# Attention context staging: store-completion counting for the three CT buffers, split by buffer set, with its consumers' waits

A Trainium2 kernel in raw Bass, reviewed for correctness before it was run.

## The reference

~~~python
import numpy as np
import jax
import jax.numpy as jnp
def _softmax(x, axis=-1):
    return jax.nn.softmax(x, axis=axis)
def _gelu(x):
    return jax.nn.gelu(x, approximate=True)
def _silu(x):
    return jax.nn.silu(x)
def _sigmoid(x):
    return jax.nn.sigmoid(x)
def _layernorm(x, axis=-1, eps=1e-05):
    m = jnp.mean(x, axis=axis, keepdims=True)
    v = jnp.var(x, axis=axis, keepdims=True)
    return (x - m) / jnp.sqrt(v + eps)
def _scatter_add(tgt, idx, src, axis=0):
    return tgt.at[idx].add(src)
def _segment_sum(src, seg, n):
    return jax.ops.segment_sum(src, seg, n)
kernel_name = 'mk_seq_preln_d2_jaxref_r8_4a1d2a'
def setup_inputs(seed: int=0):
    np.random.seed(seed)
    _w = jnp.asarray
    def _L0_attn_setup():
        import math
        import jax, jax.numpy as jnp
        import numpy as np
        NUM_HEADS = 16
        NUM_BUCKETS = 32
        def _relative_position_bucket(relative_position):
            num_buckets = NUM_BUCKETS
            n = jnp.maximum(-relative_position, 0)
            max_exact = num_buckets // 2
            is_small = n < max_exact
            n_safe = jnp.maximum(n, 1).astype(jnp.float32)
            val_if_large = max_exact + (jnp.log(n_safe / max_exact) / math.log(num_buckets / max_exact) * (num_buckets - max_exact)).astype(jnp.int32)
            val_if_large = jnp.minimum(val_if_large, num_buckets - 1)
            return jnp.where(is_small, n, val_if_large)
        key = jax.random.key(seed)
        ks = jax.random.split(key, 8)
        B, S, D = (2, 256, 128)
        s = 1.0 / math.sqrt(D)
        return {'hidden_states': jax.random.normal(ks[0], (B, S, D), jnp.float32), 'Wq': jax.random.normal(ks[1], (D, D), jnp.float32) * s, 'bq': jnp.zeros((D,), jnp.float32), 'Wk': jax.random.normal(ks[2], (D, D), jnp.float32) * s, 'bk': jnp.zeros((D,), jnp.float32), 'Wv': jax.random.normal(ks[3], (D, D), jnp.float32) * s, 'bv': jnp.zeros((D,), jnp.float32), 'rel_bias': jax.random.normal(ks[4], (NUM_BUCKETS, NUM_HEADS), jnp.float32) * 0.02}
    _L0_attn_in = _L0_attn_setup()
    def _L0_ffn_setup():
        import jax, jax.numpy as jnp
        import numpy as np
        DIM = 128
        def _reference_tuple_inner(x, W_r, W_k, W_v, mu_r, mu_k):
            B, T, C = x.shape
            x_prev = jnp.concatenate([jnp.zeros((B, 1, C), x.dtype), x[:, :-1, :]], axis=1)
            xr = mu_r * x + (1.0 - mu_r) * x_prev
            xk = mu_k * x + (1.0 - mu_k) * x_prev
            r = jax.nn.sigmoid(jnp.einsum('btc,dc->btd', xr, W_r))
            k = jnp.einsum('btc,dc->btd', xk, W_k)
            k_act = jnp.square(jax.nn.relu(k))
            out = r * jnp.einsum('btc,dc->btd', k_act, W_v)
            new_state = x[:, -1, :]
            return (out, new_state)
        key = jax.random.key(seed)
        ks = jax.random.split(key, 6)
        B, T, C = (8, 256, DIM)
        x = jax.random.normal(ks[0], (B, T, C), dtype=jnp.float32)
        s = 1.0 / np.sqrt(C)
        W_r = jax.random.uniform(ks[1], (C, C), jnp.float32, -s, s)
        W_k = jax.random.uniform(ks[2], (C, C), jnp.float32, -s, s)
        W_v = jax.random.uniform(ks[3], (C, C), jnp.float32, -s, s)
        mu_r = jax.random.uniform(ks[4], (C,), jnp.float32)
        mu_k = jax.random.uniform(ks[5], (C,), jnp.float32)
        return {'x': x, 'W_r': W_r, 'W_k': W_k, 'W_v': W_v, 'mu_r': mu_r, 'mu_k': mu_k}
    _L0_ffn_in = _L0_ffn_setup()
    def _L1_attn_setup():
        import jax, jax.numpy as jnp
        import numpy as np
        L, B, D, FF = (512, 4, 128, 512)
        EPS = 1e-05
        def layer_norm(x, w, b):
            mu = jnp.mean(x, axis=-1, keepdims=True)
            var = jnp.var(x, axis=-1, keepdims=True)
            return (x - mu) * jax.lax.rsqrt(var + EPS) * w + b
        def spiral_conv(h, lmlg, theta, last_conv_init):
            seq_len = h.shape[0]
            gamma = jnp.exp(-jnp.exp(lmlg))
            c = gamma * jnp.exp(1j * theta.astype(jnp.complex64))
            n = jnp.arange(seq_len)[:, None]
            filt = jnp.power(c[None, :], n)
            filt_fft = jnp.fft.fft(filt, n=2 * seq_len, axis=0)
            x_fft = jnp.fft.fft(h.astype(jnp.complex64), n=2 * seq_len, axis=0)
            conv = jnp.fft.ifft(filt_fft[:, None, :] * x_fft, axis=0)[:seq_len]
            last_conv = jax.lax.stop_gradient(jnp.broadcast_to(last_conv_init[None, :], (h.shape[1], h.shape[2]))).astype(jnp.complex64)
            conv_with_past = conv + last_conv[None, :, :] * filt[:, None, :] * c[None, None, :]
            return conv_with_past.real * h
        key = jax.random.key(seed)
        ks = jax.random.split(key, 10)
        return {'x': jax.random.normal(ks[0], (L, B, D), dtype=jnp.float32), 'lmlg': jax.random.normal(ks[1], (D,), dtype=jnp.float32), 'theta': jax.random.normal(ks[2], (D,), dtype=jnp.float32), 'last_conv_init': jax.random.normal(ks[3], (D,), dtype=jnp.float32), 'ln_w': jax.random.normal(ks[4], (D,), dtype=jnp.float32) * 0.1 + 1.0, 'ln_b': jax.random.normal(ks[5], (D,), dtype=jnp.float32) * 0.1, 'w1': jax.random.normal(ks[6], (D, FF), dtype=jnp.float32) / np.sqrt(D), 'b1': jax.random.normal(ks[7], (FF,), dtype=jnp.float32) * 0.02, 'w2': jax.random.normal(ks[8], (FF, D), dtype=jnp.float32) / np.sqrt(FF), 'b2': jax.random.normal(ks[9], (D,), dtype=jnp.float32) * 0.02}
    _L1_attn_in = _L1_attn_setup()
    def _L1_ffn_setup():
        import jax, jax.numpy as jnp
        import numpy as np
        DIM = 128
        HIDDEN = 352
        NUM_EXPERTS = 8
        TOP_K = 2
        BATCH, SEQ = (4, 256)
        key = jax.random.key(seed)
        ks = jax.random.split(key, 5)
        x = jax.random.normal(ks[0], (BATCH, SEQ, DIM), dtype=jnp.float32)
        gate_w = jax.random.normal(ks[1], (NUM_EXPERTS, DIM), dtype=jnp.float32) * 0.02
        w1 = jax.random.normal(ks[2], (NUM_EXPERTS, HIDDEN, DIM), dtype=jnp.float32) * 0.02
        w3 = jax.random.normal(ks[3], (NUM_EXPERTS, HIDDEN, DIM), dtype=jnp.float32) * 0.02
        w2 = jax.random.normal(ks[4], (NUM_EXPERTS, DIM, HIDDEN), dtype=jnp.float32) * 0.02
        return {'x': x, 'gate_w': gate_w, 'w1': w1, 'w3': w3, 'w2': w2}
    _L1_ffn_in = _L1_ffn_setup()
    _d = {'L0_attn_hidden_states': _L0_attn_in['hidden_states'], 'L0_attn_Wq': _L0_attn_in['Wq'], 'L0_attn_bq': _L0_attn_in['bq'], 'L0_attn_Wk': _L0_attn_in['Wk'], 'L0_attn_bk': _L0_attn_in['bk'], 'L0_attn_Wv': _L0_attn_in['Wv'], 'L0_attn_bv': _L0_attn_in['bv'], 'L0_attn_rel_bias': _L0_attn_in['rel_bias'], 'L0_ffn_W_r': _L0_ffn_in['W_r'], 'L0_ffn_W_k': _L0_ffn_in['W_k'], 'L0_ffn_W_v': _L0_ffn_in['W_v'], 'L0_ffn_mu_r': _L0_ffn_in['mu_r'], 'L0_ffn_mu_k': _L0_ffn_in['mu_k'], 'L1_attn_lmlg': _L1_attn_in['lmlg'], 'L1_attn_theta': _L1_attn_in['theta'], 'L1_attn_last_conv_init': _L1_attn_in['last_conv_init'], 'L1_attn_ln_w': _L1_attn_in['ln_w'], 'L1_attn_ln_b': _L1_attn_in['ln_b'], 'L1_attn_w1': _L1_attn_in['w1'], 'L1_attn_b1': _L1_attn_in['b1'], 'L1_attn_w2': _L1_attn_in['w2'], 'L1_attn_b2': _L1_attn_in['b2'], 'L1_ffn_gate_w': _L1_ffn_in['gate_w'], 'L1_ffn_w1': _L1_ffn_in['w1'], 'L1_ffn_w3': _L1_ffn_in['w3'], 'L1_ffn_w2': _L1_ffn_in['w2']}
    _x0 = _d['L0_attn_hidden_states']
    _d['L0_attn_hidden_states'] = jax.random.normal(jax.random.fold_in(jax.random.key(seed), 1), (2, 1024, 128), dtype=_x0.dtype)
    del _x0
    return _d
def reference(L0_attn_hidden_states, L0_attn_Wq, L0_attn_bq, L0_attn_Wk, L0_attn_bk, L0_attn_Wv, L0_attn_bv, L0_attn_rel_bias, L0_ffn_W_r, L0_ffn_W_k, L0_ffn_W_v, L0_ffn_mu_r, L0_ffn_mu_k, L1_attn_lmlg, L1_attn_theta, L1_attn_last_conv_init, L1_attn_ln_w, L1_attn_ln_b, L1_attn_w1, L1_attn_b1, L1_attn_w2, L1_attn_b2, L1_ffn_gate_w, L1_ffn_w1, L1_ffn_w3, L1_ffn_w2):
    def _L0_attn_ref(hidden_states, Wq, bq, Wk, bk, Wv, bv, rel_bias):
        import math
        import jax, jax.numpy as jnp
        import numpy as np
        NUM_HEADS = 16
        NUM_BUCKETS = 32
        def _relative_position_bucket(relative_position):
            num_buckets = NUM_BUCKETS
            n = jnp.maximum(-relative_position, 0)
            max_exact = num_buckets // 2
            is_small = n < max_exact
            n_safe = jnp.maximum(n, 1).astype(jnp.float32)
            val_if_large = max_exact + (jnp.log(n_safe / max_exact) / math.log(num_buckets / max_exact) * (num_buckets - max_exact)).astype(jnp.int32)
            val_if_large = jnp.minimum(val_if_large, num_buckets - 1)
            return jnp.where(is_small, n, val_if_large)
        B, S, D = hidden_states.shape
        H = NUM_HEADS
        dh = D // H
        q = (hidden_states @ Wq + bq).reshape(B, S, H, dh)
        k = (hidden_states @ Wk + bk).reshape(B, S, H, dh)
        v = (hidden_states @ Wv + bv).reshape(B, S, H, dh)
        scores = jnp.einsum('bqhd,bkhd->bhqk', q, k) / math.sqrt(dh)
        ctx_pos = jnp.arange(S)[:, None]
        mem_pos = jnp.arange(S)[None, :]
        buckets = _relative_position_bucket(mem_pos - ctx_pos)
        bias = rel_bias[buckets]
        bias = jnp.transpose(bias, (2, 0, 1))
        scores = scores + bias[None]
        attn = jax.nn.softmax(scores, axis=-1)
        context = jnp.einsum('bhqk,bkhd->bqhd', attn, v).reshape(B, S, D)
        return context
    def _L0_ffn_ref(x, W_r, W_k, W_v, mu_r, mu_k):
        import jax, jax.numpy as jnp
        import numpy as np
        DIM = 128
        def _reference_tuple_inner(x, W_r, W_k, W_v, mu_r, mu_k):
            B, T, C = x.shape
            x_prev = jnp.concatenate([jnp.zeros((B, 1, C), x.dtype), x[:, :-1, :]], axis=1)
            xr = mu_r * x + (1.0 - mu_r) * x_prev
            xk = mu_k * x + (1.0 - mu_k) * x_prev
            r = jax.nn.sigmoid(jnp.einsum('btc,dc->btd', xr, W_r))
            k = jnp.einsum('btc,dc->btd', xk, W_k)
            k_act = jnp.square(jax.nn.relu(k))
            out = r * jnp.einsum('btc,dc->btd', k_act, W_v)
            new_state = x[:, -1, :]
            return (out, new_state)
        return _reference_tuple_inner(x, W_r, W_k, W_v, mu_r, mu_k)[0]
    def _L1_attn_ref(x, lmlg, theta, last_conv_init, ln_w, ln_b, w1, b1, w2, b2):
        import jax, jax.numpy as jnp
        import numpy as np
        L, B, D, FF = (512, 4, 128, 512)
        EPS = 1e-05
        def layer_norm(x, w, b):
            mu = jnp.mean(x, axis=-1, keepdims=True)
            var = jnp.var(x, axis=-1, keepdims=True)
            return (x - mu) * jax.lax.rsqrt(var + EPS) * w + b
        def spiral_conv(h, lmlg, theta, last_conv_init):
            seq_len = h.shape[0]
            gamma = jnp.exp(-jnp.exp(lmlg))
            c = gamma * jnp.exp(1j * theta.astype(jnp.complex64))
            n = jnp.arange(seq_len)[:, None]
            filt = jnp.power(c[None, :], n)
            filt_fft = jnp.fft.fft(filt, n=2 * seq_len, axis=0)
            x_fft = jnp.fft.fft(h.astype(jnp.complex64), n=2 * seq_len, axis=0)
            conv = jnp.fft.ifft(filt_fft[:, None, :] * x_fft, axis=0)[:seq_len]
            last_conv = jax.lax.stop_gradient(jnp.broadcast_to(last_conv_init[None, :], (h.shape[1], h.shape[2]))).astype(jnp.complex64)
            conv_with_past = conv + last_conv[None, :, :] * filt[:, None, :] * c[None, None, :]
            return conv_with_past.real * h
        h = layer_norm(x, ln_w, ln_b)
        x = spiral_conv(h, lmlg, theta, last_conv_init) + x
        h = layer_norm(x, ln_w, ln_b)
        h = jax.nn.silu(h @ w1 + b1) @ w2 + b2
        return x + h
    def _L1_ffn_ref(x, gate_w, w1, w3, w2):
        import jax, jax.numpy as jnp
        import numpy as np
        DIM = 128
        HIDDEN = 352
        NUM_EXPERTS = 8
        TOP_K = 2
        BATCH, SEQ = (4, 256)
        orig_shape = x.shape
        xf = x.reshape(-1, x.shape[-1])
        T = xf.shape[0]
        E, K = (gate_w.shape[0], TOP_K)
        scores = jax.nn.softmax(xf @ gate_w.T, axis=-1)
        expert_weights, expert_indices = jax.lax.top_k(scores, K)
        expert_weights = expert_weights / jnp.sum(expert_weights, axis=-1, keepdims=True)
        x_rep = jnp.repeat(xf, K, axis=0)
        flat_idx = expert_indices.reshape(-1)
        y = jnp.zeros_like(x_rep)
        for e in range(E):
            m = (flat_idx == e)[:, None]
            xe = jnp.where(m, x_rep, 0.0)
            h = jax.nn.silu(xe @ w1[e].T) * (xe @ w3[e].T)
            out = h @ w2[e].T
            y = y + jnp.where(m, out, 0.0)
        y = jnp.sum(y.reshape(T, K, -1) * expert_weights[..., None], axis=1)
        return y.reshape(orig_shape)
    x = L0_attn_hidden_states
    x = x + _L0_attn_ref(_layernorm(x, axis=-1), L0_attn_Wq, L0_attn_bq, L0_attn_Wk, L0_attn_bk, L0_attn_Wv, L0_attn_bv, L0_attn_rel_bias)
    x = x + _L0_ffn_ref(_layernorm(x, axis=-1), L0_ffn_W_r, L0_ffn_W_k, L0_ffn_W_v, L0_ffn_mu_r, L0_ffn_mu_k)
    x = x + _L1_attn_ref(_layernorm(x, axis=-1), L1_attn_lmlg, L1_attn_theta, L1_attn_last_conv_init, L1_attn_ln_w, L1_attn_ln_b, L1_attn_w1, L1_attn_b1, L1_attn_w2, L1_attn_b2)
    x = x + _L1_ffn_ref(_layernorm(x, axis=-1), L1_ffn_gate_w, L1_ffn_w1, L1_ffn_w3, L1_ffn_w2)
    return x
_drawn_inputs = setup_inputs
def setup_inputs(seed=0):
    import zlib
    import numpy as np
    out = dict(_drawn_inputs(seed))
    spreads = {'L0_attn_bq': (0.0, 0.774), 'L0_attn_bk': (0.0, 0.8), 'L0_attn_bv': (0.0, 0.1)}
    factors = {'L0_attn_rel_bias': 8.0,
     'L0_ffn_W_r': 2.864,
     'L0_ffn_mu_r': 5.726,
     'L1_attn_b1': 8.0,
     'L1_attn_b2': 6.997,
     'L1_ffn_gate_w': 8.0,
     'L1_ffn_w1': 8.0,
     'L1_ffn_w3': 8.0,
     'L1_ffn_w2': 8.0}
    for name, (base, spread) in spreads.items():
        noise = np.random.default_rng([zlib.crc32(name.encode()), seed]).standard_normal(out[name].shape)
        drawn = base * np.exp(spread * noise) if base else spread * noise
        out[name] = jnp.asarray(drawn.astype(out[name].dtype))
    for name, factor in factors.items():
        out[name] = (out[name] * factor).astype(out[name].dtype)
    return out
~~~

## The kernel before

This version failed with a semaphore race:

~~~text
SemaphoreRace: Activation (I-858) waits for semaphore $148 ctx_out >= 192, which can be met by SP (I-232) (incremented it to 144), SP (I-237) (incremented it to 160), SP (I-242) (incremented it to 176), SP (I-247) (incremented it to 192) and also by SP (I-400) (incremented it to 272), SP (I-405) (incremented it to 288), SP (I-410) (incremented it to 304), SP (I-415) (incremented it to 320): on hardware the wait may pass after either.
~~~

Parts that the change does not touch are left out, as marked.

~~~python
import concourse.bass as bass
from concourse import mybir
from concourse.alu_op_type import AluOpType as ALU
from contextlib import ExitStack
import numpy as np
F32 = mybir.dt.float32
F32R = mybir.dt.float32r
U32 = mybir.dt.uint32
ACT = mybir.ActivationFunctionType
AX = mybir.AxisListType
B, S, D = 2, 1024, 128
H = 16
DH = D // H
NB = 32
NBLK = S // 128
PAIRS = B * H // 2
BAND = 32
EPS = 1e-5
DIAG, EDGE, STEP = 0, 256, 416
WCOLS = 544
ROW_STEP = 32
ROW_MAX = 46
ROWS = 48
VW = DH + 1
def buckets(n):
    n = np.maximum(n, 0)
    large = 16 + (np.log(np.maximum(n, 1).astype(np.float32) / np.float32(16)) / np.float32(np.log(2.0))
                  * np.float32(16)).astype(np.int32)
    return np.where(n < 16, n, np.minimum(large, NB - 1))
def bias_selectors():
    sel = np.zeros((NB, WCOLS), np.float32)
    for at, distances, base in ((DIAG, range(-127, 128), 0), (EDGE, range(1, 160), NB - 1), (STEP, [BAND] * 128, 0)):
        for c, n in enumerate(distances):
            sel[buckets(np.array(n)), at + c] += 1
            sel[base, at + c] -= 1
    return sel
def step_rows():
    rows = np.zeros((16, 2 * S + 2), np.float32)
    keys, queries, part = rows[:, :S], rows[:, S:2 * S], rows[:, 2 * S:]
    for r in range(1, NBLK):
        keys[2 * (r - 1):2 * r, :128 * r] = 1
        queries[2 * (r - 1):2 * r, 128 * r:128 * r + 128] = 1
    keys[14:16] = 1
    part[0:14:2, 0] = 1
    part[1:14:2, 1] = 1
    return rows
class Pair:
    def __init__(self, turn, r):
        self.turn, self.r = turn, r
        self.set = r % 3
        self.use = r // 3 + turn
    def __add__(self, n):
        return Pair(self.turn, self.r + n)
    @property
    def n(self):
        return self.turn * 3 + self.r
class Chain:
    def __init__(self, eng, sem, base=0):
        self.eng, self.sem, self.base, self.k = eng, sem, base, 0
    def mark(self, ins):
        self.k += 1
        return ins.then_inc(self.sem, 1)
    def settle(self):
        self.eng.wait_ge(self.sem, self.base + self.k)
AHEAD = 6
MAX_AT = 12
RING = 2 * 16 + 1
KB_BUFS = 4
def ring_slot(j, half):
    return 2 * j + half + (1 if j >= MAX_AT else 0)
def ring_use(slot):
    if slot == 2 * MAX_AT:
        return None
    return divmod(slot - (1 if slot > 2 * MAX_AT else 0), 2)
def attention_block(nc, ctx, io, X, CTXN, ID, later_loads, loaded):
    (x, Wq, bq, Wk, bk, Wv, bv, rel, ident_d, flip_d, sel_d, rows_d) = io
    def dram(name, shape):
        return nc.dram_tensor(name, shape, F32, kind="Internal").ap()
    QD, KD = dram("q_parts", (2, B * D, S)), dram("k_parts", (2, B * D, S))
    WD = dram("bias_vectors", (2 * H, 3, WCOLS))
    MD = dram("row_maxima", (PAIRS, 2, 2, S))
    CD = dram("context_rows", (PAIRS, 2, VW, S))
    def sb(name, shape, dt=F32):
        return ctx.enter_context(nc.sbuf_tensor("sb_" + name, shape, dt))
    def pb(name, shape):
        return ctx.enter_context(nc.psum_tensor(name, shape, F32))
    def sem(name):
        return ctx.enter_context(nc.semaphore(name))
    XT, XN = sb("xn_T", [128, B * S]), sb("xn", [128, 16, D])
    WQ, WK, WV = sb("wq", [D, D]), sb("wk", [D, D]), sb("wv", [D, D])
    BQ, BQS, BK, BV = sb("bq_col", [D, 1]), sb("bq_scaled", [D, 1]), sb("bk_col", [D, 1]), sb("bv_rows", [128, D])
    REL, SEL = sb("rel", [NB, 2 * H]), sb("sel", [NB, WCOLS])
    FLIP, FLIPR = sb("flip", [128, 128]), sb("flip_r", [128, 128], F32R)
    RW = sb("rows", [112, 2 * S + 2])
    SH, SL, STEPV = sb("step_high", [128, PAIRS]), sb("step_low", [128, PAIRS]), sb("step_values", [128, PAIRS])
    W3 = sb("bias_w", [2 * H, 3, WCOLS])
    VH = sb("v_by_pair", [128, PAIRS, NBLK, 16])
    ST, MV = sb("ln_stats", [128, 16, 6]), sb("ln_mv", [128, 16, 2])
    VE, RSTD, MHALF = sb("ln_ve", [128, 16]), sb("ln_rstd", [128, 16]), sb("minus_half", [128, 16])
    QO, KO = sb("q_operand", [128, 3, S], F32R), sb("k_operand", [128, 3, 2 * S], F32R)
    TT = sb("bias_tables", [128, 3, 2, 3, 160], F32R)
    VB = sb("v_operand", [128, 3, 2, NBLK, 32])
    P = sb("probs", [128, KB_BUFS, 2, S])
    QP, KP = (P[:, n, :, :].rearrange("p c (h t) -> p c h t", h=2) for n in range(2))
    QF, KF = (P[:, 2, n, :].rearrange("p (c t) -> p c t", c=2) for n in range(2))
    SC = sb("band_scores", [128, 2, 160])
    MX = sb("max_parts", [128, 3, 2, NBLK, 3])
    M, MHL, MR = sb("row_max", [128, 2, NBLK]), sb("max_hi_lo", [128, 2, 2, NBLK]), sb("max_rows", [32, 128])
    CT = sb("context_T", [128, 3, 512])
    CTT, SUMS = XT[:].rearrange("c (b t) -> c b t", b=B), XN[0:H].rearrange("h (b n) d -> h b (n d)", b=B)
    RS = sb("inv_sums", [128, 4, 64])
    PA = [pb(f"psA{n}", [128, 512]) for n in range(3)]
    PB = pb("psB", [128, 4 * 512])
    PV = pb("psV", [128, 512])
    names = ("w_in bias_in flip_in rows_in half_ready x_ve x_rstd xn_ready xt_psum xt_ready q_psum k_psum v_psum "
             "q_full k_full q_high0 k_high0 q_low0 k_low0 q_high1 k_high1 q_low1 k_low1 v_read bv_added w_psum w_copied w_parts w_out "
             "key_rows key_copies steps_ready step_value flip_ready vb_zero vb_ready a_ready a_used "
             "b_ready exp_done pv_done evac_done max_parts max_psum max_rows max_out max_in ctx_out ctx_in "
             "ctx_psum inv_ready ctx_ready bq_scaled m_step own_v").split()
    s = {n: sem(n) for n in names}
    x_in = [sem(f"x_in{n}") for n in range(4)]
    qk_out = [sem(f"qk_out{n}") for n in range(4)]
    ops_in = [sem(f"ops_in{n}") for n in range(3)]
    LOADS = 16 + 2
    def quarter(n):
        return PB[:, 512 * n:512 * n + 512]
    Q_BANKS = (quarter(0), quarter(3), quarter(0), quarter(3))
    K_BANKS = (quarter(1), PA[0][:], quarter(1), quarter(0))
    V_BANKS = (quarter(2), PA[1][:], quarter(2), quarter(1))
    x_v = x.rearrange("b (n p) d -> p (b n) d", p=128)
    def steady(eng, do_pair):
        do_pair(Pair(0, 0), first=True)
        with eng.Fori(0, 4) as i:
            for r in range(1, 4):
                do_pair(Pair(i, r))
        do_pair(Pair(0, 13))
        do_pair(Pair(0, 14), left=1)
        do_pair(Pair(0, 15), left=0)
    def next_tile(p, j, left):
        t = j + AHEAD
        if t < 16:
            return (p + 1, t) if left else (None, None)
        return (p + 2, t - 16) if left == 2 else (None, None)
    def tile_at(t):
        return 1 - t % 2, t // 2
    def score_bank(t, half):
        j = t - AHEAD if t >= AHEAD else t + 16 - AHEAD
        return PA[ring_slot(j, half) % 3]
    block = ctx.enter_context(nc.Block())
    @block.sync
    def _(sp):
        sp.sem_inc(s["ctx_out"], 128)
        for c in range(4):
            sp.dma_start(X[:, 4 * c:4 * c + 4, :], x_v[:, 4 * c:4 * c + 4, :]).then_inc(x_in[c], 16)
        for w, d in ((ID, ident_d), (WQ, Wq), (WK, Wk), (WV, Wv), (BQ, bq.rearrange("(p o) -> p o", o=1)),
                     (BK, bk.rearrange("(p o) -> p o", o=1))):
            sp.dma_start(w[:, :], d).then_inc(s["w_in"], 16)
        sp.dma_start(FLIP[:], flip_d).then_inc(s["flip_in"], 16)
        sp.dma_start(BV[:], bv.partition_broadcast(128)).then_inc(s["flip_in"], 16)
        sp.wait_ge(s["key_rows"], 2)
        for a in range(2):
            rows = slice(64 * a + ROW_STEP, 64 * a + ROWS)
            sp.dma_start(KO[rows, 1:3, :].bitcast(F32), KO[rows, 0:1, :].bitcast(F32).to_broadcast([16, 2, 2 * S])
                         ).then_inc(s["key_copies"], 16)
        sp.wait_ge(s["w_parts"], 2)
        sp.dma_start(WD[:], W3[:]).then_inc(s["w_out"], 16)
        def parts_out(c):
            b, half = c // 2, c % 2
            for dst, src, high, low in ((QD, QP, f"q_high{b}", f"q_low{b}"), (KD, KP, f"k_high{b}", f"k_low{b}")):
                for part, done in ((0, high), (1, low)):
                    sp.wait_ge(s[done], half + 1)
                    sp.dma_start(dst[part, b * D:b * D + D, half * 512:half * 512 + 512],
                                 src[:, c % 2, part, :]).then_inc(qk_out[c], 16)
        def load(p):
            q, k = QO[:, p.set, :].bitcast(F32), KO[:, p.set, :].bitcast(F32)
            for a in range(2):
                at = p.n * (16 * S) + a * DH * S
                for n, (qpart, kpart) in enumerate(((0, 0), (0, 1), (1, 0), (1, 1))):
                    rows = slice(64 * a + DH * n, 64 * a + DH * n + DH)
                    sp.dma_start(q[rows], bass.AP(QD.tensor, at + qpart * (B * D * S), [[S, DH], [1, S]])
                                 ).then_inc(ops_in[p.set], 16)
                    sp.dma_start(k[rows].rearrange("d (c t) -> d c t", c=2),
                                 bass.AP(KD.tensor, at + kpart * (B * D * S), [[S, DH], [0, 2], [1, S]])
                                 ).then_inc(ops_in[p.set], 16)
        def load_tables(p):
            t = TT[:, p.set, :, :, :].bitcast(F32).rearrange("p h a c -> p (h a) c")
            for at, seg, n in ((0, DIAG, 128), (128, EDGE, 32)):
                sp.dma_start(t[:, :, at:at + n], bass.AP(WD.tensor, p.n * (2 * 3 * WCOLS) + seg,
                                                         [[1, 128], [WCOLS, 6], [1, n]])).then_inc(ops_in[p.set], 16)
        def maxima(p):
            sp.wait_ge(s["max_rows"], p.n + 1)
            sp.dma_start(MD.rearrange("n a h (t q) -> n (a h t) q", q=128)[bass.ds(p.n, 1)]
                         .rearrange("o r q -> (o r) q"), MR[:]).then_inc(s["max_out"], 16)
            sp.wait_ge(s["max_out"], p.n * 16 + 16)
            for a in range(2):
                sp.dma_start(QO[64 * a + ROW_MAX:64 * a + ROWS, p.set, :].bitcast(F32),
                             MD[bass.ds(p.n, 1), :, a, :].rearrange("o r t -> (o r) t")).then_inc(s["max_in"], 16)
        def context_out(p):
            sp.wait_ge(s["evac_done"], p.n + 1)
            for a in range(2):
                for half in range(2):
                    g = 32 * (2 * a + half)
                    sp.dma_start(CD[bass.ds(p.n, 1), a, :, half * 512:half * 512 + 512]
                                 .rearrange("o c t -> (o c) t"), CT[g:g + VW, p.set, :]).then_inc(s["ctx_out"], 16)
        def context_in(b):
            at = b * (H * VW * S)
            sp.dma_start(CTT[:, b, :], bass.AP(CD.tensor, at, [[VW * S, H], [S, DH], [1, S]])
                         ).then_inc(s["ctx_in"], 16)
            sp.dma_start(SUMS[:, b, :], bass.AP(CD.tensor, at + DH * S, [[VW * S, H], [1, S]])
                         ).then_inc(s["ctx_in"], 16)
        parts_out(0)
        sp.wait_ge(s["w_out"], 16)
        load_tables(Pair(0, 0))
        parts_out(1)
        for c in range(2):
            sp.wait_ge(qk_out[c], 64)
        load(Pair(0, 0))
        load(Pair(0, 1))
        load_tables(Pair(0, 1))
        parts_out(2)
        parts_out(3)
        for c in range(2, 4):
            sp.wait_ge(qk_out[c], 64)
        maxima(Pair(0, 0))
        def do_pair(p, first=False, left=2):
            if left == 2:
                if not first:
                    sp.wait_ge(s["b_ready"], p.n * 16)
                load(p + 2)
                load_tables(p + 2)
            if not first:
                context_out(p + -1)
            if left:
                maxima(p + 1)
        steady(sp, do_pair)
        sp.wait_ge(s["ctx_out"], 128 + 64 * 8)
        context_in(0)
        context_out(Pair(0, 15))
        sp.wait_ge(s["ctx_out"], 128 + 64 * 16)
        context_in(1)
    @block.gpsimd
    def _(pool):
        pool.memset(MHALF[:], -0.5).then_inc(s["half_ready"], 1)
        pool.memset(VB[:], 0.0).then_inc(s["vb_zero"], 1)
        pool.wait_ge(s["vb_zero"], 1)
        pool.memset(VB[:, :, :, :, DH:DH + 1], 1.0).then_inc(s["vb_zero"], 1)
        pool.wait_ge(s["half_ready"], 1)
        for b in range(B):
            pool.wait_ge(s["x_ve"], b + 1)
            tiles = slice(NBLK * b, NBLK * b + NBLK)
            pool.tensor_tensor(RSTD[:, tiles], VE[:, tiles], MHALF[:, tiles], ALU.pow).then_inc(s["x_rstd"], 1)
        def steps(p):
            for a in range(2):
                rows = slice(64 * a + ROW_STEP, 64 * a + ROWS)
                pool.tensor_tensor(QO[rows, p.set, :], RW[rows, S:2 * S],
                                   STEPV[rows, bass.ds(p.n, 1)].to_broadcast([16, S]), ALU.mult
                                   ).then_inc(s["steps_ready"], 1)
        def values(p):
            for a in range(2):
                pool.tensor_copy(VB[:, p.set, a, :, 0:DH],
                                 VH[:, bass.ds(p.n, 1), :, a * DH:a * DH + DH].rearrange("p o n c -> p (o n) c")
                                 ).then_inc(s["vb_ready"], 1)
        pool.wait_ge(s["x_rstd"], 2)
        pool.wait_ge(s["vb_zero"], 2)
        pool.wait_ge(s["step_value"], 1)
        steps(Pair(0, 0))
        pool.wait_ge(s["steps_ready"], 2)
        for c in (2, 3):
            for n, (full, parts, ready, high, low) in enumerate(((QF, QP, "q_full", "q_high1", "q_low1"),
                                                                 (KF, KP, "k_full", "k_high1", "k_low1"))):
                pool.wait_ge(s[ready], c + 1)
                pool.wait_ge(s[high], c - 1)
                if n == 0:
                    pool.wait_ge(qk_out[c % 2], 64)
                pool.tensor_tensor(parts[:, c % 2, 1, :].bitcast(F32R), full[:, c % 2, :], parts[:, c % 2, 0, :],
                                   ALU.subtract).then_inc(s[low], 1)
        pool.wait_ge(s["q_low1"], 2)
        pool.wait_ge(s["k_low1"], 2)
        steps(Pair(0, 1))
        pool.wait_ge(s["v_read"], 4)
        pool.wait_ge(s["steps_ready"], 4)
        values(Pair(0, 0))
        pool.wait_ge(s["flip_in"], 32)
        pool.wait_ge(s["xn_ready"], 16)
        pool.tensor_tensor(X[:], X[:], BV[:].rearrange("p (o d) -> p o d", o=1).to_broadcast([128, 16, D]), ALU.add
                           ).then_inc(s["bv_added"], 1)
        for dst, src in later_loads:
            pool.dma_start(dst, src).then_inc(loaded, 16)
        def do_pair(p, first=False, left=2):
            if left == 2:
                if first:
                    pool.wait_ge(s["bv_added"], 1)
                else:
                    pool.wait_ge(s["b_ready"], p.n * 16)
                pool.wait_ge(s["vb_ready"], p.n * 2 + 2)
                steps(p + 2)
                pool.wait_ge(s["steps_ready"], p.n * 2 + 6)
            if left:
                if not first:
                    pool.wait_ge(s["pv_done"], (p.n - 1) * NBLK)
                values(p + 1)
        steady(pool, do_pair)
    @block.scalar
    def _(act):
        act.dma_start(SEL[:], sel_d).then_inc(s["bias_in"], 16)
        for n in range(2):
            act.dma_start(REL[:, H * n:H * n + H], rel).then_inc(s["bias_in"], 16)
        for a in range(2):
            act.dma_start(RW[64 * a + ROW_STEP:64 * a + ROWS, :], rows_d).then_inc(s["rows_in"], 16)
        act.wait_ge(s["rows_in"], 32)
        for a in range(2):
            rows = slice(64 * a + ROW_STEP, 64 * a + ROWS)
            nc.scalar.copy(KO[rows, 0, :].rearrange("r (c t) -> r c t", c=2),
                           RW[rows, 0:S].rearrange("r (o t) -> r o t", o=1).to_broadcast([16, 2, S])
                           ).then_inc(s["key_rows"], 1)
        act.wait_ge(s["w_psum"], 1)
        nc.scalar.copy(W3[:, 0, 0:512], PA[0][0:2 * H, :])
        nc.scalar.copy(W3[:, 0, 512:WCOLS], PA[1][0:2 * H, 0:WCOLS - 512]).then_inc(s["w_copied"], 1)
        act.wait_ge(s["w_in"], 16 * 6)
        nc.scalar.activation(BQS[:], BQ[:], ACT.Identity, scale=DH ** -0.5).then_inc(s["bq_scaled"], 1)
        for c in range(4):
            act.wait_ge(s["xt_psum"], c + 1)
            nc.scalar.copy(XT[:, 512 * c:512 * c + 512], PV[:]).then_inc(s["xt_ready"], 1)
            act.wait_ge(s["bq_scaled"], 1)
            for bank, full, parts, bias, scale, psum, ready, high, low in (
                    (Q_BANKS[c], QF, QP, BQS, DH ** -0.5, "q_psum", "q_full", "q_high1", "q_low0"),
                    (K_BANKS[c], KF, KP, BK, 1.0, "k_psum", "k_full", "k_high1", "k_low0")):
                act.wait_ge(s[psum], c + 1)
                if c >= 2:
                    act.wait_ge(s[low], c - 1)
                    act.wait_ge(qk_out[c % 2], 64)
                    nc.scalar.activation(parts[:, c % 2, 0, :].bitcast(F32R), bank, ACT.Identity, bias=bias[:, 0:1],
                                         scale=scale).then_inc(s[high], 1)
                nc.scalar.activation(full[:, c % 2, :], bank, ACT.Identity, bias=bias[:, 0:1], scale=scale
                                     ).then_inc(s[ready], 1)
            act.wait_ge(s["v_psum"], c + 1)
            b, half = c // 2, c % 2
            nc.scalar.copy(VH[:, 8 * b:8 * b + 8, 4 * half:4 * half + 4, :].rearrange("p m n c -> p n m c"),
                           V_BANKS[c].rearrange("p (n m c) -> p n m c", n=4, m=8)).then_inc(s["v_read"], 1)
        def max_copy(p):
            act.wait_ge(s["max_psum"], p.n + 1)
            act.wait_ge(s["max_out"], p.n * 16)
            nc.scalar.copy(MR[:], PA[2 * MAX_AT % 3][0:32, 0:128]).then_inc(s["max_rows"], 1)
        def evacuate(p):
            act.wait_ge(s["pv_done"], p.n * NBLK + NBLK)
            act.wait_ge(s["ctx_out"], p.n * 64)
            nc.scalar.copy(CT[:, p.set, :], PV[:]).then_inc(s["evac_done"], 1)
        max_copy(Pair(0, 0))
        def do_pair(p, first=False, left=2):
            for j in range(2 * NBLK):
                kb, a = j // 2, j % 2
                act.wait_ge(s["b_ready"], p.n * 16 + (j + 1))
                if a == 0 and not (first and kb < KB_BUFS):
                    act.wait_ge(s["pv_done"], p.n * NBLK + (kb - KB_BUFS + 1))
                nc.scalar.activation(P[:, kb % KB_BUFS, a, :], PB[:, 1024 * a:1024 * a + 1024],
                                     ACT.Exp).then_inc(s["exp_done"], 1)
                if j == 2 and not first:
                    evacuate(p + -1)
                if j == MAX_AT - 1 and left:
                    max_copy(p + 1)
        steady(act, do_pair)
        evacuate(Pair(0, 15))
    @block.tensor
    def _(pe):
        pe.wait_ge(s["bias_in"], 16 * 3)
        for at, out in ((0, PA[0]), (512, PA[1])):
            end = min(at + 512, WCOLS)
            nc.tensor.matmul(out[0:2 * H, 0:end - at], REL[:], SEL[:, at:end], start=True, stop=True)
        for a in range(2):
            ins = nc.tensor.matmul(PA[2][64 * a:64 * a + 64, 0:PAIRS], SEL[:, STEP:STEP + 64],
                                   REL[:].rearrange("b (n a) -> b a n", a=2)[:, a, :], start=True, stop=True)
        ins.then_inc(s["w_psum"], 1)
        def project(c):
            pe.wait_ge(s["xn_ready"], 4 * c + 4)
            if c == 0:
                pe.wait_ge(s["w_in"], 16 * 6)
            else:
                pe.wait_ge(s["xt_ready"], c)
            for n in range(4):
                ins = nc.tensor.transpose(PV[:, 128 * n:128 * n + 128], XN[:, 4 * c + n, :], ID[:])
            ins.then_inc(s["xt_psum"], 1)
            pe.wait_ge(s["xt_ready"], c + 1)
            if c == 1:
                pe.wait_ge(s["w_copied"], 1)
            if c == 2:
                pe.wait_ge(s["q_full"], 1)
                pe.wait_ge(s["k_full"], 1)
                pe.wait_ge(s["v_read"], 1)
            if c == 3:
                pe.wait_ge(s["q_full"], 3)
                pe.wait_ge(s["k_full"], 3)
            xt = XT[:, 512 * c:512 * c + 512]
            nc.tensor.matmul(Q_BANKS[c], WQ[:], xt, start=True, stop=True).then_inc(s["q_psum"], 1)
            nc.tensor.matmul(K_BANKS[c], WK[:], xt, start=True, stop=True).then_inc(s["k_psum"], 1)
            for n in range(4):
                ins = nc.tensor.matmul(V_BANKS[c][:, 128 * n:128 * n + 128], xt[:, 128 * n:128 * n + 128], WV[:],
                                       start=True, stop=True)
            ins.then_inc(s["v_psum"], 1)
        def free_bank(turn, slot):
            before, p = slot - 3, turn
            if before < 0:
                before, p = before + RING, turn + -1
            use = ring_use(before)
            if use is None:
                pe.wait_ge(s["max_rows"], p.n + 2)
                return
            used = p.n * 32 + (32 + 2 * (use[0] + AHEAD) + use[1] + 1)
            pe.wait_ge(s["a_used"], used)
        def scores(turn, j, p, t, half, fresh=False):
            a, qb = tile_at(t)
            if t == 0 and half == 0:
                pe.wait_ge(ops_in[p.set], p.use * (16 * LOADS) + 16 * LOADS)
                pe.wait_ge(s["steps_ready"], p.n * 2 + 2)
            slot = ring_slot(j, half)
            if not fresh:
                free_bank(turn, slot)
            at = 128 * qb + 128 + 512 * half
            nc.tensor.matmul(PA[slot % 3][:], QO[64 * a:64 * a + ROWS, p.set, 128 * qb:128 * qb + 128],
                             KO[64 * a:64 * a + ROWS, p.set, at:at + 512], start=True, stop=True
                             ).then_inc(s["a_ready"], 1)
        def scores_T(p, j, half, first):
            kb, a = j // 2, j % 2
            if half == 0 and not (first and j < 2):
                pe.wait_ge(s["exp_done"], p.n * 16 + (j - 1))
            lo = half * 512
            c0, c1 = max(lo, 128 * kb), min(lo + 512, 128 * kb + 160)
            nc.tensor.matmul(PB[:, 1024 * a + lo:1024 * a + lo + 512],
                             KO[64 * a:64 * a + ROWS, p.set, 128 * kb:128 * kb + 128],
                             QO[64 * a:64 * a + ROWS, p.set, lo:lo + 512], start=True, stop=c0 >= c1)
        def band_T(p, j):
            kb, a = j // 2, j % 2
            for half in range(2):
                lo = half * 512
                c0, c1 = max(lo, 128 * kb), min(lo + 512, 128 * kb + 160)
                if c0 < c1:
                    for part in (1, 2):
                        ins = nc.tensor.matmul(PB[:, 1024 * a + c0:1024 * a + c1], FLIPR[:],
                                               TT[:, p.set, a, part, c0 - 128 * kb:c1 - 128 * kb],
                                               start=False, stop=part == 2)
            ins.then_inc(s["b_ready"], 1)
        def values(p, kb):
            pe.wait_ge(s["exp_done"], p.n * 16 + (2 * kb + 2))
            if kb == 0:
                pe.wait_ge(s["vb_ready"], p.n * 2 + 2)
                if p.r:
                    pe.wait_ge(s["evac_done"], p.n)
            for a in range(2):
                for half in range(2):
                    g = 32 * (2 * a + half)
                    ins = nc.tensor.matmul(PV[g:g + 32, :], VB[:, p.set, a, kb, :],
                                           P[:, kb % KB_BUFS, a, half * 512:half * 512 + 512],
                                           start=kb == 0, stop=kb == NBLK - 1, tile_position=(0, g))
            ins.then_inc(s["pv_done"], 1)
        def max_transpose(turn, p):
            free_bank(turn, 2 * MAX_AT)
            pe.wait_ge(s["max_parts"], p.n + 1)
            nc.tensor.transpose(PA[2 * MAX_AT % 3][0:32, 0:128], MHL[:].rearrange("p a h t -> p (a h t)"), ID[:]
                                ).then_inc(s["max_psum"], 1)
        project(0)
        project(1)
        project(2)
        pe.wait_ge(s["flip_ready"], 1)
        pe.wait_ge(s["key_copies"], 32)
        pe.wait_ge(s["key_rows"], 2)
        pe.wait_ge(s["step_value"], 1)
        pe.wait_ge(s["k_full"], 2)
        pe.wait_ge(s["v_read"], 2)
        for t in range(16 + AHEAD):
            turn, j = (Pair(0, -2), t + 16 - AHEAD) if t < AHEAD else (Pair(0, -1), t - AHEAD)
            if t == 2:
                project(3)
            if t == AHEAD + MAX_AT:
                max_transpose(Pair(0, -1), Pair(0, 0))
            for half in range(2):
                scores(turn, j, Pair(0, t // 16), t % 16, half, fresh=2 * t + half < 3)
        pe.wait_ge(s["v_read"], 4)
        pe.wait_ge(s["q_full"], 4)
        pe.wait_ge(s["k_full"], 4)
        def do_pair(p, first=False, left=2):
            for j in range(2 * NBLK):
                if j == 0:
                    pe.wait_ge(s["max_in"], p.n * 32 + 32)
                if j == MAX_AT and left:
                    max_transpose(p, p + 1)
                q, t = next_tile(p, j, left)
                for half in range(2):
                    scores_T(p, j, half, first)
                    if q:
                        scores(p, j, q, t, half)
                band_T(p, j)
                if j == 1 and not first:
                    values(p + -1, NBLK - 1)
                if j % 2 and j >= 3:
                    values(p, (j - 3) // 2)
        steady(pe, do_pair)
        values(Pair(0, 15), NBLK - 1)
        pe.wait_ge(s["ctx_in"], 32 * B)
        pe.wait_ge(s["evac_done"], 16)
        for d in range(4):
            for b in range(B):
                for n in range(2):
                    at = 128 * (2 * d + n)
                    nc.tensor.transpose(quarter(d)[:, 128 * (2 * b + n):128 * (2 * b + n) + 128],
                                        CTT[:, b, at:at + 128], ID[:])
            out = (PA[0], PA[1], PA[2], PV)[d]
            for b in range(B):
                for n in range(2):
                    at = 128 * (2 * d + n)
                    ins = nc.tensor.transpose(out[:, 16 * (2 * b + n):16 * (2 * b + n) + 16],
                                              SUMS[:, b, at:at + 128], ID[0:H, 0:H])
            ins.then_inc(s["ctx_psum"], 1)
    @block.vector
    def _(dve):
        own = Chain(dve, s["own_v"])
        for b in range(B):
            tiles = range(NBLK * b, NBLK * b + NBLK)
            for n in tiles:
                if n % 4 == 0:
# ... lines 519 to 562 left out
        def reversed_table(p, a, c0, c1):
            view = TT[:, p.set, a, 0, 159 - c0:160 - c0].bitcast(F32)
            return bass.AP(view.tensor, view.offset, [list(view.ap[0]), [-1, c1 - c0]])
        def tile_max(p, t):
            a, qb = tile_at(t)
            if t == 0:
                dve.wait_ge(ops_in[p.set], p.use * (16 * LOADS) + 16 * LOADS)
            mx = MX[:, p.set, a, qb, :]
            dve.wait_ge(s["a_ready"], p.n * 32 + (2 * t + 1))
            nc.vector.tensor_reduce(mx[:, 0:1], score_bank(t, 0)[:], AX.X, ALU.max).then_inc(s["a_used"], 1)
# ... lines 573 to 579 left out
        def pair_max(p):
            dve.wait_ge(s["a_used"], p.n * 32 + 32)
            nc.vector.tensor_reduce(M[:], MX[:, p.set, :, :, :], AX.X, ALU.max).then_inc(s["m_step"], 1)
            if p.r:
                dve.wait_ge(s["max_psum"], p.n)
            dve.wait_ge(s["m_step"], p.n * 2 + 1)
            nc.vector.tensor_scalar(MHL[:, 0, :, :].bitcast(F32R), M[:], -1.0, None, ALU.mult
                                    ).then_inc(s["m_step"], 1)
            dve.wait_ge(s["m_step"], p.n * 2 + 2)
            nc.vector.scalar_tensor_tensor(MHL[:, 1, :, :].bitcast(F32R), M[:], -1.0, MHL[:, 0, :, :],
                                           ALU.mult, ALU.subtract).then_inc(s["max_parts"], 1)
        for t in range(16):
            tile_max(Pair(0, 0), t)
# ... lines 593 to 615 left out
FF = 512
NE, HID = 8, 352
MROWS = (128, 128, 96)
CH = 4
PARTS = 3 * NE
AT = {"norm1": 2, "transpose1": 3, "mix_prev": 4, "mix_now": 5, "k_r": 6, "square": 6, "v": 7, "channel_out": 8,
      "stats2": 8, "norm2": 9, "norm3": 11, "spiral1": 11, "spiral2": 14, "stats4": 14, "norm4": 17,
      "transpose2": 18, "hidden1": 19, "hidden2": 20, "mlp_out": 21, "x3": 21, "norm5": 22, "transpose3": 23}
def tail_weights(nc, ctx, w):
    def sb(name, shape):
        return ctx.enter_context(nc.sbuf_tensor("wt_" + name, shape, F32))
# ... lines 627 to 642 left out
def tail_block(nc, ctx, t, n_loads, loaded, ident, X, CTXN, out):
    def sb(name, shape, dt=F32):
        return ctx.enter_context(nc.sbuf_tensor("t_" + name, shape, dt))
    def pb(name):
        return ctx.enter_context(nc.psum_tensor(name, [128, 512], F32))
# ... lines 648 to 650 left out
    s = {n: ctx.enter_context(nc.semaphore("t_" + n)) for n in names}
    X1, X2, X3, XN = sb("x1", [128, 4, D]), sb("x2", [128, 4, D]), sb("x3", [128, 4, D]), sb("xn", [128, 4, D])
    ST, MV, VE, RSTD = sb("st", [128, 4, 6]), sb("mv", [128, 4, 2]), sb("ve", [128, 4]), sb("rstd", [128, 4])
    MHALF, HOLD = sb("mhalf", [128, 4]), sb("hold", [128, 3])
    XNT = sb("xnt", [128, 2, 257])
    MU1 = sb("mu1", [128, 2])
    XR, XK = sb("xr", [128, 2, 256]), sb("xk", [128, 2, 256])
    KR, KA, RS = sb("kr", [128, 512]), sb("ka", [128, 512]), sb("rs", [128, 4, D])
    A, HH, U, Y, ACC = (sb(n, [128, 4, D]) for n in ("a", "h", "u", "y", "acc"))
    H2T, HIDT, XMT = sb("h2t", [128, 512]), sb("hidt", [128, 4, 512]), sb("xmt", [128, 512])
    XMH, XML = sb("xm_high", [128, 512], F32R), sb("xm_low", [128, 512], F32R)
    HIGH = {n: sb(n + "_high", [D, NE, HID], F32R) for n in ("w1", "w3")}
    LOW = {n: sb(n + "_low", [D, NE, HID], F32R) for n in ("w1", "w3")}
# ... lines 664 to 666 left out
    DL, EX, SM, RW, EW = (sb(n, [128, 4]) for n in ("dl", "ex", "sm", "rw", "ew"))
    E1, E2, G = sb("e1", [128, 4, NE]), sb("e2", [128, 4, NE]), sb("g", [128, 4, NE])
    SU, HM = sb("su", [128, 2, 512]), sb("hm", [128, 2, 3, 512])
    OUT = sb("out", [128, 4, D])
    PU, PVV, PY = [pb("pu0"), pb("pu1")], [pb("pv0"), pb("pv1")], [pb("py0"), pb("py1")]
# ... lines 672 to 677 left out
    NORMS = 5
# ... lines 679 to 723 left out
    def _(act):
# ... lines 725 to 760 left out
        def to_experts(c):
# ... lines 762 to 764 left out
            nc.scalar.activation(EX[:], DL[:], ACT.Exp).then_inc(s["gap_exp"], 1)
        act.sem_inc(s["silu"], 2)
        run(act, to_experts, part, lambda c: None)
    @block.tensor
# ... lines 769 to 854 left out
    def _(dve):
        V = nc.vector
        dve.sem_inc(s["hm"], 2)
        dve.sem_inc(s["added"], 2)
        dve.sem_inc(s["stored"], 16)
        dve.wait_ge(loaded, 16 * n_loads)
        own = Chain(dve, s["own_c"])
# ... lines 862 to 865 left out
        ROUND = float(1.5 * 2 ** 23)
# ... lines 867 to 884 left out
        PRE_MARKS, ROUTE_MARKS = 59, 18
# ... lines 886 to 1052 left out
def program(nc, a, out):
    ctx = ExitStack()
    with ctx:
        X = ctx.enter_context(nc.sbuf_tensor("x", [128, B * NBLK, D], F32))
        CTXN = ctx.enter_context(nc.sbuf_tensor("context", [128, B, NBLK, D], F32))
        ID = ctx.enter_context(nc.sbuf_tensor("sb_ident", [128, 128], F32))
        loaded = ctx.enter_context(nc.semaphore("loaded"))
# ... lines 1060 to 1065 left out
def kernel(**inputs):
# ... lines 1067 to 1086 left out
    aps = {n[3:]: nc.dram_tensor(n, a.shape, _mybir.dt.from_np(a.dtype), kind="ExternalInput").ap()
           for n, a in arrays.items()}
    out = nc.dram_tensor("out", (B, S, D), F32, kind="ExternalOutput").ap()
# ... lines 1090 to 1093 left out
~~~

## The change

Each head pair's context is evacuated from PSUM into one of three CT slots, and SP stores it to the DRAM tensor CD with four DMAs. The single completion semaphore for these stores is replaced by one per slot, each pre-charged with 64, so that a slot's count refers only to stores from that slot. ScalarE waits on its own slot's count before overwriting it. SP waits on all three counts before it reads CD back in the transposed layout.

~~~diff
--- before.py
+++ after.py
@@ -114,14 +114,15 @@
     PV = pb("psV", [128, 512])
     names = ("w_in bias_in flip_in rows_in half_ready x_ve x_rstd xn_ready xt_psum xt_ready q_psum k_psum v_psum "
              "q_full k_full q_high0 k_high0 q_low0 k_low0 q_high1 k_high1 q_low1 k_low1 v_read bv_added w_psum w_copied w_parts w_out "
              "key_rows key_copies steps_ready step_value flip_ready vb_zero vb_ready a_ready a_used "
-             "b_ready exp_done pv_done evac_done max_parts max_psum max_rows max_out max_in ctx_out ctx_in "
+             "b_ready exp_done pv_done evac_done max_parts max_psum max_rows max_out max_in ctx_in "
              "ctx_psum inv_ready ctx_ready bq_scaled m_step own_v").split()
     s = {n: sem(n) for n in names}
     x_in = [sem(f"x_in{n}") for n in range(4)]
     qk_out = [sem(f"qk_out{n}") for n in range(4)]
     ops_in = [sem(f"ops_in{n}") for n in range(3)]
+    ctx_out = [sem(f"ctx_out{n}") for n in range(3)]
     LOADS = 16 + 2
     def quarter(n):
         return PB[:, 512 * n:512 * n + 512]
     Q_BANKS = (quarter(0), quarter(3), quarter(0), quarter(3))
@@ -148,9 +149,10 @@
         return PA[ring_slot(j, half) % 3]
     block = ctx.enter_context(nc.Block())
     @block.sync
     def _(sp):
-        sp.sem_inc(s["ctx_out"], 128)
+        for n in range(3):
+            sp.sem_inc(ctx_out[n], 64)
         for c in range(4):
             sp.dma_start(X[:, 4 * c:4 * c + 4, :], x_v[:, 4 * c:4 * c + 4, :]).then_inc(x_in[c], 16)
         for w, d in ((ID, ident_d), (WQ, Wq), (WK, Wk), (WV, Wv), (BQ, bq.rearrange("(p o) -> p o", o=1)),
                      (BK, bk.rearrange("(p o) -> p o", o=1))):
@@ -200,9 +202,9 @@
             for a in range(2):
                 for half in range(2):
                     g = 32 * (2 * a + half)
                     sp.dma_start(CD[bass.ds(p.n, 1), a, :, half * 512:half * 512 + 512]
-                                 .rearrange("o c t -> (o c) t"), CT[g:g + VW, p.set, :]).then_inc(s["ctx_out"], 16)
+                                 .rearrange("o c t -> (o c) t"), CT[g:g + VW, p.set, :]).then_inc(ctx_out[p.set], 16)
         def context_in(b):
             at = b * (H * VW * S)
             sp.dma_start(CTT[:, b, :], bass.AP(CD.tensor, at, [[VW * S, H], [S, DH], [1, S]])
                          ).then_inc(s["ctx_in"], 16)
@@ -232,12 +234,13 @@
                 context_out(p + -1)
             if left:
                 maxima(p + 1)
         steady(sp, do_pair)
-        sp.wait_ge(s["ctx_out"], 128 + 64 * 8)
+        for n in range(3):
+            sp.wait_ge(ctx_out[n], 64 + 64 * 5)
         context_in(0)
         context_out(Pair(0, 15))
-        sp.wait_ge(s["ctx_out"], 128 + 64 * 16)
+        sp.wait_ge(ctx_out[0], 64 + 64 * 6)
         context_in(1)
     @block.gpsimd
     def _(pool):
         pool.memset(MHALF[:], -0.5).then_inc(s["half_ready"], 1)
@@ -342,9 +345,9 @@
             act.wait_ge(s["max_out"], p.n * 16)
             nc.scalar.copy(MR[:], PA[2 * MAX_AT % 3][0:32, 0:128]).then_inc(s["max_rows"], 1)
         def evacuate(p):
             act.wait_ge(s["pv_done"], p.n * NBLK + NBLK)
-            act.wait_ge(s["ctx_out"], p.n * 64)
+            act.wait_ge(ctx_out[p.set], p.use * 64 + 64)
             nc.scalar.copy(CT[:, p.set, :], PV[:]).then_inc(s["evac_done"], 1)
         max_copy(Pair(0, 0))
         def do_pair(p, first=False, left=2):
             for j in range(2 * NBLK):
~~~

## The check

The check is the build for the chip, then a run in the instruction-level simulator with its race detector on. The run must end, and the outputs must be finite and agree with the reference within bounds. The ways it can end:

A. it passes
B. a data race: two accesses to the same memory (SBUF, PSUM or DRAM) that nothing orders, a PSUM bank conflict among them
C. a semaphore race: a wait that different increments can meet, or an increment or clear that is not ordered with a wait and can change what the wait sees
D. deadlock or hang: instructions wait on each other for ever, whether the build finds the cycle, the simulator stops, or the run times out
E. NaN or inf turns up in an output or on the way
F. wrong values: finite, but they differ from the reference by more than the check allows
G. a read of memory that was never written or still holds another tile's data, or an access out of bounds
H. the build refuses the kernel: no space, an operand or instruction that the hardware rules do not allow, or a check of the builder such as low-precision accumulation
I. the chip stops the program with an error

## The review, before the run

**Old fault.** With one `ctx_out`, evacuation of pair 3 waited for 192. Stores of pairs 0, 1 and 2 could all be in flight by then, so 64 from a later pair could stand in for pair 0. The Trainium skill's DMA page gives the reason: DMAs on one queue need not complete in order, so each in-flight slot needs its own semaphore.

**Slot indexing.** `set = r % 3` and `use = r // 3 + turn`.
- In the loop `turn` is i and r is 1..3. `p + -1` at r=1 gives `Pair(i, 0)`, with set 0, use i and n = 3i.
- In every case set = n % 3 and use = n // 3, including the peeled pairs 13, 14 and 15.

**ACT wait.** `act.wait_ge(ctx_out[p.set], p.use * 64 + 64)`.
- Pairs 0, 1, 2 wait for 64, met by `sp.sem_inc(ctx_out[n], 64)`.
- Pair 3 waits for 128, which is 64 plus the four 16s of pair 0.
- Pair 15 waits for 384, which is 64 plus five stores (pairs 0, 3, 6, 9, 12).

**Can another increment meet it?** The next stores on the same semaphore belong to pair p itself. They are issued after `sp.wait_ge(s["evac_done"], p.n + 1)`, and that increment comes from the copy behind this wait. At each wait only the needed increments exist, so the reported race is closed.

**Final SP waits.**
- After `context_out(14)` each set has five stores, so `64 + 64 * 5` = 384 is reached on all three.
- Pair 15 is set 0 and brings it to 448 = `64 + 64 * 6`.
- `context_in(0)` needs pairs 0–7 and `context_in(1)` needs pairs 8–15; both are covered.
- Every increment is eventually waited for, so none is left outstanding at block exit.

**Deadlock from the change.** `evacuate(15)` needs `pv_done` 128 and `ctx_out[0]` 384, and nothing from `context_in`. PE's `ctx_in` wait comes after `values(Pair(0, 15), NBLK - 1)`. In the loop, ACT waits for the store of the pair three earlier, which SP issued several steps before. No cycle appears.

**CT and CD hazards.** The CT read-after-write is ordered by `evac_done`, and its overwrite by the slot semaphore. CD reads follow full counts, and `context_out(15)` writes a region that `context_in(0)` does not read. CTT and SUMS reuse XT and XN, whose PE reads precede `pv_done`, `evac_done` and SP's wait.

**Other DMA semaphores in the loop.**
- `max_out` is waited for by SP after each DMA.
- The next `max_in` pair follows PE's previous wait through `max_psum` and `max_rows`.
- `ops_in` for a set is refilled only after `b_ready` of that set's previous pair, which follows both the PE and DVE waits.
- `ctx_in` is waited for at its full total of 64.

**PSUM.** `values` at kb=0 waits for `evac_done` before rewriting PV. The final transposes wait for `evac_done` 16, after every Exp has read PB.

**Build and numerics.** Two semaphores are added on balance. `1 + i` expressions already occur through `p.use` in `scores`. No arithmetic, shape or buffer changed.

**Least trusted place.** This is the peeled end, which the earlier run may never have reached.
- In pair 14, `max_transpose(p, p + 1)` calls `free_bank(turn, 24)`. The earlier slot is 21, so `ring_use` gives (10, 1).
- The wait is `a_used >= 14*32 + 32 + 32 + 2` = 514, while 16 pairs of 32 tile reductions make 512.
- The omitted DVE lines must supply two more increments when no further tiles exist. The old text has the same need, and the explicit `left` handling suggests it is met, but the visible code does not prove it.
- Tail semaphores such as `stored` are likewise mostly out of sight.

The changed area closes completely. The remaining risk lies in unchanged, unseen code.

A 0.65, B 0.05, C 0.11, D 0.09, E 0.01, F 0.05, G 0.02, H 0.01, I 0.01

Forecast: A

## The result

The version deadlocked.

~~~text
DeadlockException: Deadlock detected!
simulate(): machine quiescent with 17 timeline(s) still parked — deadlock:
  core 0 I-1224: parked on SemWait { wait: SyncWait { sync_type: semaphore, id: 144, ant_name: Some("max_psum"), wait_mode: sem_ge_imm, wait_value: Some(16), wait_reg: None }, receive_overhead_ns: 4 }
  core 0 I-2913: parked on SemWait { wait: SyncWait { sync_type: semaphore, id: 138, ant_name: Some("a_used"), wait_mode: sem_ge_imm, wait_value: Some(514), wait_reg: None }, receive_overhead_ns: 12 }
  core 0 I-4182: parked on SemWait { wait: SyncWait { sync_type: semaphore, id: 149, ant_name: Some("ctx_psum"), wait_mode: sem_ge_imm, wait_value: Some(1), wait_reg: None }, receive_overhead_ns: 7 }
  core 0 I-4184: parked on DeviceAcquire { device: Engine { engine: DVE, component: WAIT_STAGE }, role: OTHER, parts: DeviceParts { mask: 65535, mode: 0 } }
  core 0 I-4185: parked on DeviceAcquire { device: Engine { engine: DVE, component: WAIT_STAGE }, role: OTHER, parts: DeviceParts { mask: 65535, mode: 0 } }
  core 0 I-4187: parked on DeviceAcquire { device: Engine { engine: DVE, component: WAIT_STAGE }, role: OTHER, parts: DeviceParts { mask: 65535, mode: 0 } }
  core 0 I-4189: parked on DeviceAcquire { device: Engine { engine: DVE, component: WAIT_STAGE }, role: OTHER, parts: DeviceParts { mask: 65535, mode: 0 } }
  core 0 I-4190: parked on DeviceAcquire { device: Engine { engine: DVE, component: WAIT_STAGE }, role: OTHER, parts: DeviceParts { mask: 65535, mode: 0 } }
  core 0 I-4192: parked on DeviceAcquire { device: Engine { engine: DVE, component: WAIT_STAGE }, role: OTHER, parts: DeviceParts { mask: 65535, mode: 0 } }
  core 0 I-4194: parked on DeviceAcquire { device: Engine { engine: DVE, component: WAIT_STAGE }, role: OTHER, parts: DeviceParts { mask: 65535, mode: 0 } }
  core 0 I-4195: parked on DeviceAcquire { device: Engine { engine: DVE, component: WAIT_STAGE }, role: OTHER, parts: DeviceParts { mask: 65535, mode: 0 } }
  core 0 I-4217: parked on SemWait { wait: SyncWait { sync_type: semaphore, id: 96, ant_name: Some("barrier_Pool_Activation_PE_DVE_SP_gather"), wait_mode: sem_ge_imm, wait_value: Some(4), wait_reg: None }, receive_overhead_ns: 8 }
  core 0 I-472: parked on SemWait { wait: SyncWait { sync_type: semaphore, id: 145, ant_name: Some("max_rows"), wait_mode: sem_ge_imm, wait_value: Some(16), wait_reg: Non
~~~

## The repair

A later version passed the same check. Against the failing version:

~~~diff
--- before.py
+++ after.py
@@ -448,20 +448,21 @@
                 if p.r:
                     pe.wait_ge(s["evac_done"], p.n)
             for a in range(2):
                 for half in range(2):
                     g = 32 * (2 * a + half)
                     ins = nc.tensor.matmul(PV[g:g + 32, :], VB[:, p.set, a, kb, :],
                                            P[:, kb % KB_BUFS, a, half * 512:half * 512 + 512],
                                            start=kb == 0, stop=kb == NBLK - 1, tile_position=(0, g))
             ins.then_inc(s["pv_done"], 1)
-        def max_transpose(turn, p):
-            free_bank(turn, 2 * MAX_AT)
+        def max_transpose(turn, p, last=False):
+            if not last:
+                free_bank(turn, 2 * MAX_AT)
             pe.wait_ge(s["max_parts"], p.n + 1)
             nc.tensor.transpose(PA[2 * MAX_AT % 3][0:32, 0:128], MHL[:].rearrange("p a h t -> p (a h t)"), ID[:]
                                 ).then_inc(s["max_psum"], 1)
         project(0)
         project(1)
         project(2)
         pe.wait_ge(s["flip_ready"], 1)
         pe.wait_ge(s["key_copies"], 32)
         pe.wait_ge(s["key_rows"], 2)
@@ -478,19 +479,19 @@
                 scores(turn, j, Pair(0, t // 16), t % 16, half, fresh=2 * t + half < 3)
         pe.wait_ge(s["v_read"], 4)
         pe.wait_ge(s["q_full"], 4)
         pe.wait_ge(s["k_full"], 4)
         def do_pair(p, first=False, left=2):
             for j in range(2 * NBLK):
                 if j == 0:
                     pe.wait_ge(s["max_in"], p.n * 32 + 32)
                 if j == MAX_AT and left:
-                    max_transpose(p, p + 1)
+                    max_transpose(p, p + 1, last=left == 1)
                 q, t = next_tile(p, j, left)
                 for half in range(2):
                     scores_T(p, j, half, first)
                     if q:
                         scores(p, j, q, t, half)
                 band_T(p, j)
                 if j == 1 and not first:
                     values(p + -1, NBLK - 1)
                 if j % 2 and j >= 3:
~~~

## Which parts matter

Each of these was run through the same check:

- only the part of the repair at lines 457 to 458 (from `def max_transpose(turn, p):`) of the failing version: deadlocked, as before

## Why

**Where the wait sits.** PE's `max_transpose(turn, p)` first calls `free_bank(turn, 2 * MAX_AT)`, which is slot 24. The call is made at `j == MAX_AT` (12) whenever `left` is nonzero, so it is also made in the peeled `do_pair(Pair(0, 14), left=1)`.

**The number.** `free_bank` steps back three slots, to slot 21. `ring_use(21)` gives (10, 1).
- The wait is `p.n * 32 + (32 + 2 * (use[0] + AHEAD) + use[1] + 1)` = 448 + 32 + 32 + 1 + 1 = 514. This is the tool's `a_used` 514 at I-2913.
- It names the tile that position 10 of this pair would have produced, t = 10 + 6 = 16. That would be tile 0 of a pair 16, and the last pair is 15.
- `next_tile` emits such a tile only for `left == 2`. With `left == 1` and t = 16 it returns `(None, None)`.

**Why it is never met.** PE's last `scores` call comes at j = 9 of pair 14 (tile 15 of pair 15), before the wait in PE's program. No `scores` call follows it, and pair 15 has `left=0`. The tile reduction visible on DVE waits for `a_ready` from such a matmul. Sixteen pairs of 32 give 512, so 514 asks for work that does not exist. This is an unsatisfiable wait, and no cycle is needed.

**The other waits that the tool prints follow from it.**
- `max_psum` gets one increment before pair 0 and one from each of pairs 0 to 13, so it stands at 15.
- ACT, at j = 11 of pair 14, has reached `max_copy(Pair 15)` and waits for `max_psum` 16 (I-1224).
- SP, in `maxima(Pair 15)`, waits for `max_rows` 16 (I-472), which that copy would raise.
- DVE is parked on `ctx_psum` 1, which only PE's final transposes raise.

**The reviewed change.** The per-slot `ctx_out` semaphores have nothing to do with this. `free_bank`, `next_tile` and `max_transpose` are the same in the version before. That version was stopped at a wait for 192, the old `p.n * 64` of pair 3, long before pair 14.

**The repair.** It has two parts.
- The definition gains `last=False` and skips `free_bank` when `last` is set. Run alone, this deadlocked as before, because no caller sets the flag and the behaviour is unchanged.
- The call `max_transpose(p, p + 1, last=left == 1)` sets it for pair 14 only. Alone it would pass an argument that the old definition does not take (not run).

Both parts are needed.

**Cure, not silencing.** With `free_bank` skipped, `pe.wait_ge(s["max_parts"], p.n + 1)` still stands, asking for 16.
- The sixteenth `max_parts` comes from `pair_max` of pair 15, which begins with `dve.wait_ge(s["a_used"], p.n * 32 + 32)` = 512.
- Slot 24 lies in `PA[0]`. The last scores written there are slot 18: tile 15, half 0, whose reduction is count 511.
- ACT's copy of the previous transpose out of this bank was awaited earlier, through `max_rows`, before slot 27 of pair 13's turn.
- So every reader of the bank has finished before the transpose overwrites it.

The repaired version passed the whole check.

**Not settled.** The tool does not print the value of `a_used` when it stopped. Some DVE lines are left out, so 512 is counted from the visible code and agrees with the message rather than being read from it. The tool's list is cut short.

## On a chip

Yes: the wait for 514 asks for two increments that nothing in the printed code makes, so PE would stop there on a chip too and the run would end in a timeout. This rests on the counts in the code and on the Trainium skill's page "Debugging Trainium Hangs", which lists unsatisfiable semaphore waits as a cause of hangs; no chip run is shown.

## The review in hindsight

The review found the fault and then talked itself out of it. It worked out `a_used >= 14*32 + 32 + 32 + 2` = 514 against 512, noted that "no further tiles exist", and called this the least trusted place. It still gave D only 0.09.

The step that went wrong is "The old text has the same need, and the explicit `left` handling suggests it is met". Neither half is evidence. The review had itself said that the earlier run may never have reached this place, so the old text vouched for nothing. The `left` handling was assumed to reach the wait. In PE's `do_pair`, `left` goes into `next_tile` and into the guard `if j == MAX_AT and left`. It does not go into `free_bank`, which computes its count as if every position had produced a tile.

The visible lines could have moved the odds. `tile_max` waits for `a_ready` before it reduces, only `scores` raises `a_ready`, and PE calls `scores` no more after j = 9 of pair 14. A 513th tile reduction would therefore wait for an `a_ready` that never comes. Only an extra increment in the lines left out could have met 514, and no visible line adds one to `a_used`. A shortfall worked out in numbers deserved the forecast.

The analysis of the `ctx_out` change itself was sound: the version that passed keeps that change.

## What to carry to other kernels

When a software pipeline's last turns are peeled, recompute every wait whose threshold is a formula over steady-state positions, and check that the work it names is still issued in the shortened turn. Compare the highest threshold with the total number of increments in the whole program. A run that stopped early says nothing about code after the stopping point, so a fix for the first failure calls for a fresh reading of the unchanged end of the kernel. Before dropping such a wait, check that other waits already order every earlier reader of the buffer; here `max_parts` covers the last one.
